# A change to a kernel

A Trainium2 kernel in raw Bass. Each change is traced through the code before it is run; then its result is given, and at the end why.

## The inputs

From the reference program:

~~~python
kernel_name = 'mk_decoder_preln_d2_seqx_r8_e7a213'
~~~

The reference program's inputs, by name, type and shape:

~~~text
x: float32 [2, 512, 128]
ctx_1024: float32 [2, 77, 128]
mask_BxSxS2_bk1: bool [2, 512, 77]
mask_Bx1x1xS2_if1: int32 [2, 1, 1, 77]
L0_attn_W_in: float32 [384, 128]
L0_attn_W_out: float32 [128, 128]
L0_attn_W_g1: float32 [128, 128]
L0_attn_W_g2: float32 [128, 128]
L0_attn_ln_w: float32 [128]
L0_xattn_Wq: float32 [128, 128]
L0_xattn_bq: float32 [128]
L0_xattn_Wk: float32 [128, 128]
L0_xattn_bk: float32 [128]
L0_xattn_Wv: float32 [128, 128]
L0_xattn_bv: float32 [128]
L0_xattn_Wo: float32 [128, 128]
L0_xattn_bo: float32 [128]
L0_ffn_Wr: float32 [128, 8]
L0_ffn_br: float32 [8]
L0_ffn_W1: float32 [8, 128, 256]
L0_ffn_W3: float32 [8, 128, 256]
L0_ffn_W2: float32 [8, 256, 128]
L1_attn_Wq: float32 [128, 128]
L1_attn_bq: float32 [128]
L1_attn_Wk: float32 [128, 128]
L1_attn_bk: float32 [128]
L1_attn_Wv: float32 [128, 128]
L1_attn_bv: float32 [128]
L1_xattn_Wq: float32 [128, 128]
L1_xattn_bq: float32 [128]
L1_xattn_Wk: float32 [128, 128]
L1_xattn_bk: float32 [128]
L1_xattn_Wv: float32 [128, 128]
L1_xattn_bv: float32 [128]
L1_xattn_Wo: float32 [128, 128]
L1_xattn_bo: float32 [128]
L1_ffn_Wr: float32 [128, 8]
L1_ffn_W1: float32 [8, 128, 512]
L1_ffn_b1: float32 [8, 512]
L1_ffn_W2: float32 [8, 512, 128]
L1_ffn_b2: float32 [8, 128]
~~~

## The kernel

This version passes the check below. Parts that the changes do not touch are left out, as marked.

~~~python
from collections import namedtuple
from contextlib import ExitStack
import numpy as np
import concourse.bass as bass
from concourse import mybir
ALU = mybir.AluOpType
ACT = mybir.ActivationFunctionType
AX = mybir.AxisListType
F32 = mybir.dt.float32
F32R = mybir.dt.float32r
BF16 = mybir.dt.bfloat16
U32 = mybir.dt.uint32
I32 = mybir.dt.int32
U8 = mybir.dt.uint8
B, S, D = 2, 512, 128
P = 128
TPB = S // P
NT = B * TPB
KEYS, H, HD = 77, 16, 8
HK = H * KEYS
GH = 4
NG = H // GH
GF = GH * HD
GK = GH * KEYS
NJ = 3
REST = GK - 2 * P
JROWS = [P, P, 2 * REST]
JCOL = ((0, GK + REST), (P, GK + REST + P), (2 * P, 2 * P))
NM = 2 * NJ
NBLK = 2 * NG + NG // 2
MKEYS = ((0, 25), (25, 51), (51, KEYS))
MC = len(MKEYS)
MN = 26
NPAIR = NT // 2
HV = H - GH
def parted(l, i):
    return l == 0 or i >= 3
def partings(g):
    return sum(parted(n // NT, n % NT) for n in range(g))
E0, I0 = 8, 256
C0 = I0 // P
E1, I1 = 8, 512
C1 = I1 // P
CAP = int(S / E1 * 1.25)
SLOTS = E1 * CAP
NY = SLOTS // P
YT_AT = [-(-P * (k + 1) // CAP) + 1 for k in range(NY)]
MIX = P + 2 * E1
DPT_ORDER = [(0, 0), (0, 1), (1, 0), (0, 2), (1, 1), (1, 2), (0, 3), (1, 3), (0, 4), (1, 4)]
DPT_EARLY = 2
LEVELS = 8
EPS = 1e-5
BIG = 1024.0
XSCALE = float(HD) ** -0.5
ASCALE = float(D) ** -0.5
LN_X, LN_X0, LN_X0E, LN_F0, LN_ATT, LN_X1, LN_F1, LN_F1E = range(8)
LN_AT = {kb: n for n, kb in enumerate([
    (LN_X, 0), (LN_X, 1), (LN_X0, 0), (LN_X0E, 0), (LN_X0, 1), (LN_X0E, 1), (LN_F0, 0), (LN_F0, 1),
    (LN_ATT, 0), (LN_X1, 0), (LN_ATT, 1), (LN_X1, 1), (LN_F1, 0), (LN_F1, 1), (LN_F1E, 1)])}
def rows(k, b):
    if k in (LN_X0, LN_X0E) or (b and k in (LN_F1, LN_F1E)):
        return b * TPB + (2 if k in (LN_X0E, LN_F1E) else 0), 2
    return b * TPB, TPB
def norm_before(k, b):
    k = {LN_F1E: LN_F1, LN_X0E: LN_X0}.get(k, k)
    return max([n + 1 for (_, bb), n in LN_AT.items() if bb == b and n < LN_AT[k, b]], default=0)
def x0_unit(u):
    return LN_X0E if u % 2 else LN_X0, u // 2
def queries(l, b):
    return NPAIR * l + b
O_BANK = (1, 3, 5, 6)
OUT_BANK = (0, 2, 5, 6)
def block_at(j, k):
    return NG * j + k if j < 2 else 2 * NG + k // 2
def mask_at(j, k):
    return 2 * j + k % 2
def pair_bank(p):
    return 3 if p == NPAIR - 1 else 6
UNITS = [(b, e) for b in range(B) for e in range(E0)]
def down_bank(i):
    return 6 if i == len(UNITS) - 1 else 4
LEVEL_BANK = ((5, 6), (7, 4))
LG_BANK, Q_BANK = (1, 7), (0, 2)
VREP_AT = (((3, 0), (1, 0), (2, 0)), ((6, 0), (6, 2 * P), (7, 0)))
A_TILES = ((0,), (1, 3), (2,))
A_COLS = (S, S, 2 * P)
A_PLACE = {0: (0, 0), 1: (1, 0), 3: (1, 3 * P), 2: (2, 0)}
A_BANK = ((5, 6, 5, 6, 5, 6, 5), (5, 6, 7, 5, 6, 4, 6))
def columns(*parts):
    at, out = 0, {}
    for name, n in parts:
        out[name] = (at, n)
        at += n
    return out, at
EARLY, EARLY_N = columns(("ident", P), ("win", 3 * D), ("wg1", D), ("wg2", D), ("wout", D), ("lnw", 1))
FIRST_N = P + 3 * D
GLA_MASK_N = P + (LEVELS - 1) * P // 2
WORK, WORK_N = columns(
# ... lines 99 to 106 left out
HALF, HALF_N = columns(("ident", P), ("below", P), ("ones", P), ("future", P), ("maskout", GH * MN))
FILL_START = 14
FILL_LEVELS = (2, 3)
FILL_GLA = (5, 4)
FILL_ROUTING = (6, 4, 3)
FILL_OTHER = 6
def program(nc, x, early, glamask, work, half, padmask, keymask, keyrows, ffn0, ffn1, out):
    ctx = ExitStack()
    with ctx:
        def sb(name, shape, dt=F32):
            return ctx.enter_context(nc.sbuf_tensor(name, shape, dt))
        X = sb("X", [P, NT, D])
        N = sb("N", [P, NT, D])
# ... lines 120 to 135 left out
        grstd = sb("grstd", [P, NT])
        def wk(name, lo=0, n=None):
            at, size = WORK[name]
            return work_sb[:, at + lo:at + (size if n is None else lo + n)]
        def ea(name, lo=0, n=None):
            at, size = EARLY[name]
            return early_sb[:, at + lo:at + (size if n is None else lo + n)]
        def hf(name, rows=P):
            at, size = HALF[name]
            return half_sb[0:rows, at:at + size].bitcast(BF16)
        def arena(name, cols):
            offset = -(-nc.sbuf_base // 32) * 32
            return sb(name, [P, cols]), offset
# ... lines 149 to 154 left out
        yT = region_a[:, ndp:ndp + nyt].rearrange("p (b n) -> p b n", b=B)
        yhi = nc.alloc_sbuf_tensor_at("yhi", [P, B, NY, D], F32R, offset=offset_a + 4 * (ndp + nyt))
        ylo = nc.alloc_sbuf_tensor_at("ylo", [P, B, NY, D], F32R, offset=offset_a + 4 * (ndp + 2 * nyt))
# ... lines 158 to 161 left out
        ffn1_sb = region_e[:, :].rearrange("p (e m i) -> p e m i", e=E1, m=2)
# ... lines 163 to 182 left out
        qT = sb("qT", [P, B, S])
# ... lines 184 to 197 left out
        wslot = sb("wslot", [P, B, NY])
# ... lines 199 to 215 left out
        h1 = region_d[:, nx:nx + nh].rearrange("p (i c n) -> p i c n", i=2, c=C1)
        vrep_sb = region_d[:, 0:B * NJ * 2 * D].rearrange("p (b j n) -> p b j n", b=B, j=NJ)
        banks = ctx.enter_context(nc.psum_tensor("banks", [P, 8, 512], F32))
        bank = [banks[:, i, :] for i in range(8)]
# ... lines 220 to 232 left out
        s = namedtuple("Signals", names)(*[ctx.enter_context(nc.semaphore(n)) for n in names])
# ... lines 234 to 237 left out
        ident = ea("ident")
        def total(level, b):
            if level == 0:
                return seq(decay, b)
            at = sum(NT * P >> i for i in range(1, level))
            n = S >> level
            return totals[:, at + b * n:at + (b + 1) * n]
        def totalled(level, b):
            return b * (LEVELS - 1) + level
        def rows_made(b, j, half_):
            return b * TPB * (1 + half_) + j + 1
        @block.sync
        def _(sp):
            sp.dma_start(X[:, 0:TPB, :], x[0].rearrange("(j p) d -> p j d", p=P)).then_inc(s.x_in0, 16)
            sp.dma_start(early_sb[:, 0:FIRST_N], early[:, 0:FIRST_N]).then_inc(s.early_in, 16)
            sp.dma_start(X[:, TPB:NT, :], x[1].rearrange("(j p) d -> p j d", p=P)).then_inc(s.x_in1, 16)
            sp.dma_start(early_sb[:, FIRST_N:], early[:, FIRST_N:]).then_inc(s.rest_in, 16)
            sp.dma_start(glam[:, 0:GLA_MASK_N], glamask).then_inc(s.glam_in, 16)
            sp.dma_start(work_sb[:, :], work).then_inc(s.work_in, 16)
            sp.wait_ge(s.work_in, 16)
            sp.dma_start(ffn0_sb[:, :, :, :], ffn0.rearrange("p (e m i) -> p e m i", e=E0, m=3)).then_inc(s.ffn0_in, 16)
            sp.wait_ge(s.gu, C0 * len(UNITS))
            sp.dma_start(ffn1_sb[:, :, :, :], ffn1.rearrange("p (e m i) -> p e m i", e=E1, m=2)).then_inc(s.ffn1_in, 16)
            for b in range(B):
                sp.wait_ge(s.final, b + 1)
                sp.dma_start(out[b].rearrange("(j p) d -> p j d", p=P),
                             X[:, b * TPB:(b + 1) * TPB, :]).then_inc(s.out_done, 16)
            sp.wait_ge(s.out_done, 16 * B)
        @block.gpsimd
        def _(pool):
            pool.memset(A, 0.0).then_inc(s.A_zero, 1)
            pool.wait_ge(s.early_in, 16)
            pool.wait_ge(s.rest_in, 16)
            pool.dma_start(half_sb[:, :], half).then_inc(s.half_in, 16)
            pool.dma_start(keymask_sb[:, :], keymask).then_inc(s.masks_in, 16)
            pool.dma_start(keyrows_sb[:, :, :], keyrows).then_inc(s.masks_in, 16)
            pool.wait_ge(s.x_in1, 16)
            pool.dma_start(padmask_sb[:, :], padmask).then_inc(s.masks_in, 16)
            pool.memset(minus[:, :], -1.0 / P).then_inc(s.minus, 1)
            for b in range(B):
                pool.wait_ge(s.f_ready, b + 1)
                for lv in range(1, LEVELS):
                    if lv > 1:
                        pool.wait_ge(s.tot_step, totalled(lv - 1, b))
                    t = total(lv - 1, b).rearrange("p (n two) -> p n two", two=2)
                    pool.tensor_tensor(total(lv, b), t[:, :, 0], t[:, :, 1], ALU.mult).then_inc(s.tot_step, 1)
            for lv in range(1, LEVELS):
                for b in range(B):
# ... lines 286 to 293 left out
                    right = t[:, :, 1].rearrange("p (n one) -> p n one", one=1).broadcast_to([P, S // (2 * seg), seg])
                    pool.tensor_tensor(kv, kv, right, ALU.mult).then_inc(s.ks_step, 1)
            pool.wait_ge(s.work_in, 16)
            pool.wait_ge(s.kT_ready, 1)
            def key_blocks(l, b):
                pool.tensor_tensor(
                    kblk[:, l, b, :].rearrange("p (h k) -> p h k", h=GH),
                    kT[:, l, b * KEYS:(b + 1) * KEYS].rearrange("p (one k) -> p one k", one=1).broadcast_to([P, GH, KEYS]),
                    wk("headmask").rearrange("p (h one) -> p h one", one=1).broadcast_to([P, GH, KEYS]), ALU.mult).then_inc(s.kblk_ready, 1)
            def values(l, b):
                pool.wait_ge(s.vr_kept, NJ * (b + 1))
                m = wk("summask") if l == 0 else rowm1[:, b, :, :].rearrange("p m f -> p (m f)")
                pool.tensor_tensor(
                    vblk[:, l, b, :, :].rearrange("p j (g f) -> p j g f", g=NG // 2),
                    vrep_sb[:, b, :, l * D:(l + 1) * D].rearrange("p j (g f) -> p j g f", g=NG // 2),
                    m.rearrange("p (j one f) -> p j one f", j=NJ, one=1).broadcast_to([P, NJ, NG // 2, 2 * GF]), ALU.mult).then_inc(s.vb_ready, 1)
            for l in range(2):
                for b in range(B):
                    key_blocks(l, b)
            values(0, 0)
            def add_bias(l, b):
                pool.wait_ge(s.bo_ready, 1)
                pool.wait_ge(s.normed, TPB * (LN_AT[LN_X1 if l else LN_X0E, b] + 1))
                xs = X[:, b * TPB:(b + 1) * TPB, :]
                bo = wk("bo1" if l else "bo0").rearrange("p (one d) -> p one d", one=1).broadcast_to([P, TPB, D])
                pool.tensor_tensor(xs, xs, bo, ALU.add).then_inc(s.x_bias, 1)
            def attention(b):
                pool.wait_ge(s.a_max, b + 1)
                pool.partition_all_reduce(gmax[:, b:b + 1], amax[:, b, 3:4], P, bass.bass_isa.ReduceOp.max).then_inc(s.a_gmax, 1)
                pool.wait_ge(s.a_sum, b + 1)
                pool.partition_all_reduce(gsum[:, b:b + 1], asum[:, b, 3:4], P, bass.bass_isa.ReduceOp.add).then_inc(s.a_gsum, 1)
            pool.dma_start(whi[:, :, :], ffn0.rearrange("p (e m i) -> p e (m i)", e=E0, m=3)[:, :, 0:2 * I0]).then_inc(s.w_hi, 16)
            add_bias(0, 0)
# ... lines 327 to 342 left out
            add_bias(1, 1)
            pool.tensor_copy(mix[:, :, 0:P], ident.rearrange("p (one c) -> p one c", one=1).broadcast_to([P, NT, P])).then_inc(s.mix, 1)
            for n, (b, t, m) in enumerate(((0, 0, TPB), (1, 0, 2), (1, 2, 2))):
                pool.wait_ge(s.n_hi, n + 1)
# ... lines 347 to 349 left out
        def _(act):
            def ln_rstd(k, b):
                i = LN_AT[k, b]
                moments, logvar, rstd = moments2[:, i % 2], logvar2[:, i % 2], rstd2[:, i % 2]
                act.wait_ge(s.moments, i + 1)
                if i >= 2:
                    act.wait_ge(s.normed, TPB * (i - 1))
                n = rows(k, b)[1]
                act.activation(logvar[:, 0:n], moments[:, 0:n, 1], ACT.Ln, bias=tiny[:, 0:1]).then_inc(s.logvar, 1)
                act.wait_ge(s.logvar, i + 1)
                act.activation(rstd[:, 0:n], logvar[:, 0:n], ACT.Exp, scale=-0.5).then_inc(s.rstd, 1)
            def ln_out(k, b):
                act.wait_ge(s.turned, LN_AT[k, b] + 1)
                if k == LN_F0:
                    act.copy(xhi[:, b, :], bank[7][:, :]).then_inc(s.x_hi, 1)
                t, n = rows(k, b)
                act.copy(nT[:, t * P:(t + n) * P], bank[7][:, 0:n * P]).then_inc(s.nT, 1)
# ... lines 367 to 388 left out
            def value_rows(b, js):
                for j in js:
                    k, at = VREP_AT[b][j]
                    act.wait_ge(s.vrep, NJ * b + max(i for i in range(NJ) if VREP_AT[b][i][0] == k) + 1)
                    act.copy(vrep_sb[:, b, j, :], bank[k][:, at:at + 2 * D]).then_inc(s.vr_kept, 1)
# ... lines 394 to 403 left out
            def gla_rstd(u):
                act.wait_ge(s.g_moments, u + 1)
                act.activation(glogvar[:, 2 * u:2 * u + 2], gmoments[:, 2 * u:2 * u + 2, 1], ACT.Ln, bias=tiny[:, 0:1]).then_inc(s.g_logvar, 1)
                act.wait_ge(s.g_logvar, u + 1)
                act.activation(grstd[:, 2 * u:2 * u + 2], glogvar[:, 2 * u:2 * u + 2], ACT.Exp, scale=-0.5).then_inc(s.g_rstd, 1)
            def gla_turned(u):
                act.wait_ge(s.og_T, u + 1)
                act.copy(pair(g1T, u), bank[4][:, 0:2 * P]).then_inc(s.ogT_ready, 1)
            def query0(u):
                act.wait_ge(s.q_mm, u + 1)
                if u == 0:
                    act.wait_ge(s.bq_scaled, 1)
                act.activation(qT[:, u // 2, (u % 2) * 2 * P:(u % 2 + 1) * 2 * P], bank[7 if u else 0][:, 0:2 * P], ACT.Identity,
                               bias=bqs[:, 0:1], scale=XSCALE).then_inc(s.xq_ready, 1)
            def norm_hi(k, b):
                act.wait_ge(s.normed, TPB * (LN_AT[k, b] + 1))
                t, n = rows(k, b)
                act.copy(xhi[:, b, (t % TPB) * P:(t % TPB + n) * P], N[:, t:t + n, :].rearrange("p j d -> p (j d)")).then_inc(s.n_hi, 1)
            def query1(b):
                act.wait_ge(s.q_mm, queries(1, b) + 1)
                act.wait_ge(s.score, TPB * (b + 1))
                act.activation(qT[:, b, :], bank[7 if b else 5][:, :], ACT.Identity, bias=bqs[:, 1:2], scale=XSCALE).then_inc(s.xq_ready, 1)
            def turned_probs(l, i, j):
                g = l * NT + i
                buf, t, r = g // 2 % 2, g % 2, JROWS[j]
                if t == 0 and j == 0 and g // 2 >= 2:
                    act.wait_ge(s.pv, g // 2 - 1)
                act.wait_ge(s.pT, NJ * g + j + 1)
                at, n = block_at(j, 0), NG if j < 2 else NG // 2
                act.copy(ptT[buf][0:r, at:at + n, t, :],
                         bank[4 + (NJ * g + j) % 2][0:r, 0:n * P].rearrange("p (c q) -> p c q", c=n)).then_inc(s.pT_ready, 1)
            def inverse(n):
                act.wait_ge(s.pv, n + 1)
                act.activation(logsum[:, :], bank[pair_bank(n % NPAIR)][:, 2 * P:4 * P], ACT.Ln).then_inc(s.log_r, 1)
                act.wait_ge(s.log_r, n + 1)
                if n:
                    act.wait_ge(s.heads_r, n)
                act.activation(rsum[:, :], logsum[:, :], ACT.Exp, scale=-1.0).then_inc(s.rsum_r, 1)
# ... lines 442 to 459 left out
            def router_exp(b):
                cf = coef[:, b * TPB:(b + 1) * TPB, :]
                act.wait_ge(s.b_shift, b + 1)
                act.activation(cf, cf, ACT.Exp).then_inc(s.b_exp, 1)
            def probs_exp(l, i):
                g = l * NT + i
                act.wait_ge(s.probs_ready, g + 1)
                n = (HV if parted(l, i) else H) * KEYS
                act.activation(probs[:, g % 2, 0:n], probs[:, g % 2, 0:n], ACT.Exp).then_inc(s.exp_ready, 1)
            def last_heads(l, i):
                g = l * NT + i
                act.wait_ge(s.rmax, g + 1)
                if g >= 2:
                    act.wait_ge(s.pT, NJ * (g - 1))
                for h in range(GH):
                    last = act.activation(probs[:, g % 2, (HV + h) * KEYS:(HV + h + 1) * KEYS], bank[NG - 1][:, h * KEYS:(h + 1) * KEYS],
                                          ACT.Exp, bias=rowmax[:, g % 2, HV + h:HV + h + 1])
                last.then_inc(s.high, 1)
# ... lines 478 to 595 left out
            def dispatched(b, halves):
                for hf_ in halves:
                    act.wait_ge(s.xd, 2 * b + hf_ + 1)
                    act.copy(xd[:, 4 * hf_:4 * hf_ + 4, b, :],
                             bank[6 * b + hf_][:, 0:4 * CAP].rearrange("p (e c) -> p e c", e=4)).then_inc(s.xd_ready, 1)
            ln_rstd(LN_F1, 1)
            ln_rstd(LN_F1E, 1)
# ... lines 603 to 607 left out
            def turned_slots(n):
                b, k = DPT_ORDER[n]
                act.wait_ge(s.dpT, n + 1)
                act.copy(dpT[:, b, k, :, :].rearrange("p (m j) c -> p m (j c)", m=2), banks[:, 0:2, 0:2 * MIX]).then_inc(s.dpT_ready, 1)
            dispatched(0, (0, 1))
            turned_slots(0)
            dispatched(1, (0,))
            turned_slots(1)
            for it in range(E1):
                for c in (2, 3):
                    act.wait_ge(s.h_mm, 2 * it + 2)
                    if it >= 2 and c == 2:
                        act.wait_ge(s.y_mm, it - 1)
                    last = act.activation(h1[:, it % 2, c, :], bank[3][:, (c % 2) * B * CAP:(c % 2 + 1) * B * CAP], ACT.Relu,
                                          bias=wk("b1", it * C1 + c, 1))
                last.then_inc(s.h_act, 1)
                if it == 0:
                    dispatched(1, (1,))
                turned_slots(it + DPT_EARLY)
            for b in range(B):
                act.wait_ge(s.comb, b + 1)
                act.copy(qT[:, b, :], bank[6 + b][:, :]).then_inc(s.out_T, 1)
        @block.vector
        def _(dve):
            def ln_stats(k, b, src):
                i = LN_AT[k, b]
                if i >= 2:
                    dve.wait_ge(s.normed, TPB * (i - 1))
                t, n = rows(k, b)
                for j in range(n):
                    last = dve.bn_stats(stats2[:, i % 2, j, :], src[:, t + j, :])
                last.then_inc(s.stats, 1)
            def ln_aggregate(k, b):
                i = LN_AT[k, b]
                stats, moments = stats2[:, i % 2], moments2[:, i % 2]
                n = rows(k, b)[1]
                dve.wait_ge(s.stats, i + 1)
                for j in range(n):
                    last = dve.bn_aggr(moments[:, j, :], stats[:, j, :])
                last.then_inc(s.moments, 1)
            def ln_moments(k, b, src):
                ln_stats(k, b, src)
                ln_aggregate(k, b)
            def ln_norm(k, b, src):
                i = LN_AT[k, b]
                moments, rstd = moments2[:, i % 2], rstd2[:, i % 2]
                dve.wait_ge(s.rstd, i + 1)
                if norm_before(k, b):
                    dve.wait_ge(s.turned, norm_before(k, b))
                t, n = rows(k, b)
                for j in range(n):
                    dve.tensor_scalar(N[:, t + j, :], src[:, t + j, :], moments[:, j, 0:1],
                                      rstd[:, j:j + 1], ALU.subtract, ALU.mult).then_inc(s.normed, TPB // n)
            def ln(k, b, src):
                ln_moments(k, b, src)
                ln_norm(k, b, src)
# ... lines 664 to 673 left out
            for b in range(B):
                dve.wait_ge(s.p_v, b + 1)
                dve.tensor_copy(seq(v, b), bank[3][:, :]).then_inc(s.v_ready, 1)
                dve.wait_ge(s.sigq, b + 1)
                dve.tensor_tensor(seq(qp, b), bank[Q_BANK[b]][:, :], seq(sig, b), ALU.mult).then_inc(s.q_ready, 1)
            dve.wait_ge(s.glam_in, 16)
            dve.wait_ge(s.A_zero, 1)
            for lv in range(LEVELS):
                for b in range(B):
                    i = B * lv + b
                    dve.wait_ge(s.level_mm, i + 1)
                    if lv == 0:
                        dve.wait_ge(s.f_ready, b + 1)
                        dve.tensor_tensor(seq(qp, b), seq(qp, b), seq(decay, b), ALU.mult).then_inc(s.qp_step, 1)
                    else:
                        seg = 1 << (lv - 1)
# ... lines 690 to 694 left out
                        left = left.rearrange("p (n one) -> p n one", one=1).broadcast_to([P, S // (2 * seg), seg])
                        dve.tensor_tensor(qv, qv, left, ALU.mult).then_inc(s.qp_step, 1)
                    if lv:
                        dve.wait_ge(s.level_kept, i - B + 1)
# ... lines 699 to 710 left out
                if lv == 3:
                    dve.wait_ge(s.w_mm, 1)
                    dve.tensor_tensor(woutc[:, :], wln[:, :], bank[2][:, 2 * D:3 * D], ALU.add).then_inc(s.w_c, 1)
            dve.wait_ge(s.bo_mm, 1)
            bo = work_sb[:, WORK["bo0"][0]:WORK["bo0"][0] + 2 * D]
            dve.tensor_tensor(bo, bo, bank[3][:, 0:2 * D], ALU.add).then_inc(s.bo_ready, 1)
            for c in range(3):
                for b in range(B):
# ... lines 719 to 731 left out
            def key_masks():
                dve.tensor_scalar(keep1[:, :, :], keyrows_sb[:, :, :], 0.0, None, ALU.not_equal).then_inc(s.rowm, 1)
                dve.tensor_scalar(maskrow[:, :], keymask_sb[:, :], 0.0, -1e18, ALU.is_equal, ALU.mult).then_inc(s.maskrow, 1)
                dve.wait_ge(s.rowm, 1)
                for b in range(B):
                    dve.tensor_tensor(
                        rowm1[:, b, :, :], wk("summask").rearrange("p (j f) -> p j f", j=NM),
                        keep1[:, b, :].rearrange("p (j one) -> p j one", one=1).broadcast_to([P, NM, GF]),
                        ALU.mult).then_inc(s.rowm, 1)
            def gated(u):
                dve.wait_ge(s.o_ready, u + 1)
                dve.wait_ge(s.gate_ready, u // 2 + 1)
                dve.tensor_tensor(pair(og, u), bank[O_BANK[u]][:, 0:2 * P], pair(gate, u), ALU.mult).then_inc(s.og_ready, 1)
            def gla_moments(u):
                dve.wait_ge(s.og_ready, u + 1)
                for t in (2 * u, 2 * u + 1):
                    last = dve.bn_stats(gstats[:, t, :], tile(og, t))
                last.then_inc(s.g_stats, 1)
                dve.wait_ge(s.g_stats, u + 1)
                for t in (2 * u, 2 * u + 1):
                    last = dve.bn_aggr(gmoments[:, t, :], gstats[:, t, :])
                last.then_inc(s.g_moments, 1)
            def add_gla(u):
                dve.wait_ge(s.p_out, u + 1)
                dve.wait_ge(s.g_rstd, u + 1)
                for j in range(2):
                    t = 2 * u + j
                    last = dve.scalar_tensor_tensor(out=X[:, t, :], in0=bank[OUT_BANK[u]][:, j * P:(j + 1) * P],
                                                    scalar=grstd[:, t:t + 1], in1=X[:, t, :], op0=ALU.mult, op1=ALU.add)
                last.then_inc(s.x_gla, 1)
            def x0_moments(u):
                dve.wait_ge(s.x_gla, u + 1)
                ln_moments(*x0_unit(u), X)
# ... lines 765 to 776 left out
            def router(k, b):
# ... lines 778 to 781 left out
                if k == 0:
                    dve.tensor_tensor(logits[:, tb, :], lg, wk("br0").rearrange("p (one e) -> p one e", one=1).broadcast_to([P, TPB, E0]),
                                      ALU.add).then_inc(s.logit, 1)
                    dve.wait_ge(s.logit, b + 1)
                    lg = logits[:, tb, :]
# ... lines 787 to 804 left out
            def softmax_two(b):
                tb = slice(b * TPB, (b + 1) * TPB)
                dve.wait_ge(s.ediff, b + 1)
                dve.tensor_scalar(two[:, 2, tb], two[:, 1, tb], 1.0, None, ALU.add).then_inc(s.one, 1)
                dve.wait_ge(s.one, b + 1)
                dve.reciprocal(two[:, 0, tb], two[:, 2, tb]).then_inc(s.w1, 1)
                dve.wait_ge(s.w1, b + 1)
                dve.tensor_tensor(two[:, 2, tb], two[:, 0, tb], two[:, 1, tb], ALU.mult).then_inc(s.w2, 1)
                dve.wait_ge(s.w2, b + 1)
                for r, w in ((0, 0), (1, 2)):
# ... lines 815 to 817 left out
                dve.wait_ge(s.coef_p, b + 1)
                dve.tensor_tensor(coef[:, tb, :], sel[:, 0, tb, :], sel[:, 1, tb, :], ALU.add).then_inc(s.coef, 1)
            def chosen(b):
                tb = slice(b * TPB, (b + 1) * TPB)
                dve.tensor_tensor(selh[:, tb, :], sel[:, 0, tb, :], sel[:, 1, tb, :], ALU.add).then_inc(s.selh, 1)
            def softmax_all(b):
                tb = slice(b * TPB, (b + 1) * TPB)
                dve.wait_ge(s.b_exp, b + 1)
                dve.tensor_reduce(two[:, 0, tb], coef[:, tb, :], AX.X, ALU.add).then_inc(s.b_sum, 1)
                dve.wait_ge(s.b_sum, b + 1)
                dve.reciprocal(two[:, 1, tb], two[:, 0, tb]).then_inc(s.b_rec, 1)
                dve.wait_ge(s.b_rec, b + 1)
                dve.tensor_tensor(coef[:, tb, :], coef[:, tb, :], two[:, 1, tb].rearrange("p (j one) -> p j one", one=1).broadcast_to([P, TPB, E1]),
                                  ALU.mult).then_inc(s.b_prob, 1)
            def coef_parts(b):
                tb = slice(b * TPB, (b + 1) * TPB)
                dve.wait_ge(s.b_prob, b + 1)
                dve.tensor_copy(mix[:, tb, P:P + E1], coef[:, tb, :]).then_inc(s.c_hi, 1)
                dve.wait_ge(s.c_hi, b + 1)
                dve.tensor_tensor(mix[:, tb, P + E1:MIX], coef[:, tb, :], mix[:, tb, P:P + E1], ALU.subtract).then_inc(s.c_lo, 1)
            def slot_weight(n):
                b, k = DPT_ORDER[n]
                dve.wait_ge(s.dpT_ready, n + 1)
                if n >= 2:
                    dve.wait_ge(s.w_slot, n - 1)
                dve.tensor_tensor(wpart[:, n % 2, :, :], dpT[:, b, k, :, P:MIX],
                                  wk("slotof", k * 2 * E1, 2 * E1).rearrange("p (one e) -> p one e", one=1).broadcast_to([P, TPB, 2 * E1]),
                                  ALU.mult).then_inc(s.w_part, 1)
                dve.wait_ge(s.w_part, n + 1)
                dve.tensor_reduce(wslot[:, b, k:k + 1], wpart[:, n % 2, :, :].rearrange("p j e -> p (j e)"), AX.X, ALU.add).then_inc(s.w_slot, 1)
            def weighted_rows(k):
                dve.wait_ge(s.yt, k + 1)
                for b in range(B):
                    dve.wait_ge(s.w_slot, DPT_ORDER.index((b, k)) + 1)
                    dve.tensor_scalar(yhi[:, b, k, :], bank[5][:, b * D:(b + 1) * D], wslot[:, b, k:k + 1], None, ALU.mult).then_inc(s.y_hi, 1)
                    dve.wait_ge(s.y_hi, B * k + b + 1)
                    dve.scalar_tensor_tensor(out=ylo[:, b, k, :], in0=bank[5][:, b * D:(b + 1) * D], scalar=wslot[:, b, k:k + 1],
                                             in1=yhi[:, b, k, :], op0=ALU.mult, op1=ALU.subtract).then_inc(s.y_lo, 1)
            def slots_of(b):
                tb = slice(b * TPB, (b + 1) * TPB)
                dve.wait_ge(s.pos, b + 1)
                dve.wait_ge(s.selh, b + 1)
                dve.scalar_tensor_tensor(out=slot[:, tb, :], in0=selh[:, tb, :], scalar=-BIG,
                                         in1=bank[4][:, 0:TPB * E1].rearrange("p (j e) -> p j e", j=TPB),
                                         op0=ALU.mult, op1=ALU.add).then_inc(s.slot, 1)
            def dispatch_rows(b, tiles, experts=(0, E1)):
                dve.wait_ge(s.slot, b + 1)
                lo, hi = experts
                for j in range(b * TPB + tiles[0], b * TPB + tiles[1]):
                    dve.tensor_tensor(disp[:, j, lo:hi, :],
                                      wk("slots").rearrange("p (one c) -> p one c", one=1).broadcast_to([P, hi - lo, CAP]),
                                      slot[:, j, lo:hi].rearrange("p (e one) -> p e one", one=1).broadcast_to([P, hi - lo, CAP]),
                                      ALU.is_equal).then_inc(s.disp, 1)
            def attention(b, part):
                if part == 0:
                    dve.wait_ge(s.a_v, b + 1)
                    dve.tensor_tensor(av_sb[:, b * TPB:(b + 1) * TPB, :], bank[A_BANK[b][2]][:, :].rearrange("p (j d) -> p j d", j=TPB),
                                      wk("abv").rearrange("p (one d) -> p one d", one=1).broadcast_to([P, TPB, D]),
                                      ALU.add).then_inc(s.av_ready, 1)
                elif part == 1:
                    for k, n in enumerate(A_COLS):
# ... lines 879 to 882 left out
                elif part == 2:
                    dve.wait_ge(s.a_exp, 3 * b + 3)
                    dve.tensor_reduce(asum[:, b, 3:4], asum[:, b, 0:3], AX.X, ALU.add).then_inc(s.a_sum, 1)
                else:
                    dve.wait_ge(s.a_gsum, b + 1)
# ... lines 888 to 891 left out
                    dve.scalar_tensor_tensor(out=xs, in0=bank[A_BANK[b][6]][:, :], scalar=rtot[:, b:b + 1], in1=xs,
                                             op0=ALU.mult, op1=ALU.add).then_inc(s.x_att, 1)
            def heads(l, p):
                n = l * NPAIR + p
                dve.wait_ge(s.rsum_r, n + 1)
                if n >= 2:
                    dve.wait_ge(s.wo, n - 1)
                dve.tensor_tensor(headsT[:, n % 2, :], bank[pair_bank(p)][:, 0:2 * P], rsum[:, :], ALU.mult).then_inc(s.heads_r, 1)
            def residual(l, p):
                n = l * NPAIR + p
                dve.wait_ge(s.wo, n + 1)
                dve.wait_ge(s.x_bias, B * l + 2 * p // TPB + 1)
                xs = X[:, 2 * p:2 * p + 2, :].rearrange("p j d -> p (j d)")
                dve.tensor_tensor(xs, xs, bank[7][:, 0:2 * P], ALU.add).then_inc(s.x_res, 1)
            def cross(l):
                for i in range(NT + 2):
# ... lines 908 to 911 left out
                    if i < NT:
# ... lines 913 to 927 left out
                        dve.tensor_tensor(
                            probs[:, g % 2, 0:m * GK].rearrange("p (m h k) -> p m h k", m=m, h=GH), sc[:, 0:m],
                            mx[:, 0:m].rearrange("p m (h one) -> p m h one", one=1).broadcast_to([P, m, GH, KEYS]),
                            ALU.add).then_inc(s.probs_ready, 1)
                    if 5 <= i < NT and i % 2:
                        residual(l, (i - 5) // 2)
# ... lines 934 to 971 left out
            for i in range(len(UNITS) + 1):
                if i < len(UNITS):
                    for c in range(C0):
                        u = C0 * i + c
                        dve.wait_ge(s.act, u + 1)
                        if i >= 2:
                            dve.wait_ge(s.down, i - 1)
                        dve.tensor_tensor(hid[:, i % 2, c, :], bank[2 * (u % 2) + 1][:, :], gact[:, u % 2, :], ALU.mult).then_inc(s.hid, 1)
                        if (i, c) == (0, 1):
                            dve.wait_ge(s.x_res, NPAIR)
# ... lines 982 to 1037 left out
            softmax_all(1)
            coef_parts(1)
            for n in range(DPT_EARLY):
                slot_weight(n)
            for it in range(E1 + 2):
                if it < E1:
                    dve.wait_ge(s.h_mm, 2 * it + 1)
                    if it >= 2:
                        dve.wait_ge(s.y_mm, it - 1)
                    for c in range(2):
                        last = dve.tensor_scalar(h1[:, it % 2, c, :], bank[2][:, c * B * CAP:(c + 1) * B * CAP],
                                                 wk("b1", it * C1 + c, 1), 0.0, ALU.add, ALU.max)
                    last.then_inc(s.h_dve, 1)
                if 1 <= it <= E1:
                    slot_weight(it - 1 + DPT_EARLY)
                for k in range(NY):
                    if YT_AT[k] == it:
                        weighted_rows(k)
                if 1 <= it <= E1:
                    e = it - 1
                    dve.wait_ge(s.y_mm, e + 1)
                    dve.tensor_scalar(yT[:, :, e * CAP:(e + 1) * CAP], bank[4][:, 0:B * CAP].rearrange("p (b c) -> p b c", b=B),
                                      wk("b2", e, 1), None, ALU.add).then_inc(s.y_ready, 1)
            for b in range(B):
                dve.wait_ge(s.out_rows, b + 1)
                xs = X[:, b * TPB:(b + 1) * TPB, :].rearrange("p j d -> p (j d)")
                dve.tensor_tensor(xs, xs, bank[b][:, :], ALU.add).then_inc(s.final, 1)
        @block.tensor
        def _(pe):
            def mm(o, l, r, start=True, stop=True, **kw):
                return pe.matmul(o, lhsT=l, rhs=r, start=start, stop=stop, **kw)
            def warm(n, o):
                for _ in range(n):
                    mm(o[:, 0:512], hf("ident"), half_sb[:, 0:512].bitcast(BF16))
            def ln(k, b, residuals=0):
                i = LN_AT[k, b]
                if i:
                    pe.wait_ge(s.nT, i)
                if residuals:
                    pe.wait_ge(s.x_res, residuals)
                t, n = rows(k, b)
                for j in range(n):
                    pe.wait_ge(s.normed, TPB * i + (j + 1) * TPB // n)
                    last = pe.transpose(bank[7][:, j * P:(j + 1) * P], N[:, t + j, :], ident)
                last.then_inc(s.turned, 1)
            def turned(k, b):
                pe.wait_ge(s.nT, LN_AT[k, b] + 1)
# ... lines 1085 to 1188 left out
            def gla_turn(u):
                pe.wait_ge(s.level_kept, B * LEVELS)
                pe.wait_ge(s.og_ready, u + 1)
                if u:
                    pe.wait_ge(s.ogT_ready, u)
                for j in range(2):
                    last = pe.transpose(bank[4][:, j * P:(j + 1) * P], tile(og, 2 * u + j), ident)
                last.then_inc(s.og_T, 1)
            def gla_out(u):
                pe.wait_ge(s.ogT_ready, u + 1)
                pe.wait_ge(s.state_ready, 3 * B)
                pe.wait_ge(s.w_c, 1)
                for j in range(2):
                    last = mm(bank[OUT_BANK[u]][:, j * P:(j + 1) * P], tile(g1T, 2 * u + j), woutc[:, :])
                last.then_inc(s.p_out, 1)
            def query0(u):
                turned(*x0_unit(u))
                if u == 2:
                    pe.wait_ge(s.vr_kept, NJ * B)
                mm(bank[7 if u else 0][:, 0:2 * P], wk("wq0"), pair(nT, u)).then_inc(s.q_mm, 1)
            def query1(b):
                turned(LN_X1, b)
                mm(bank[7 if b else 5][:, :], wk("wq1"), seq(nT, b)).then_inc(s.q_mm, 1)
            def router(l, b):
                turned(LN_F1 if l else LN_F0, b)
                for j in range(TPB):
                    last = mm(bank[4 + b][:, j * E0:(j + 1) * E0], tile(nT, b * TPB + j), wk(f"wr{l}"))
                last.then_inc(s.r_mm, 1)
# ... lines 1217 to 1317 left out
            def project(l, p):
                n = l * NPAIR + p
                pe.wait_ge(s.heads_r, n + 1)
                if n:
                    pe.wait_ge(s.x_res, n)
                pe.wait_ge(s.xq_ready, queries(1, B) if l else queries(1, 0))
                pe.wait_ge(s.nT, LN_AT[LN_X1 if l else LN_X0E, 1] + 1 + (p >= 2))
                for t in range(2):
                    last = mm(bank[7][:, t * P:(t + 1) * P], headsT[:, n % 2, t * P:(t + 1) * P], wk(f"wo{l}"))
                last.then_inc(s.wo, 1)
# ... lines 1328 to 1401 left out
            def positions(b):
                pe.wait_ge(s.selh, b + 1)
                for j in range(TPB):
                    for i in range(j + 1):
                        last = mm(bank[4][:, j * E1:(j + 1) * E1], hf("below") if i == j else hf("ones"), selh[:, b * TPB + i, :],
                                  start=(i == 0), stop=(i == j))
                last.then_inc(s.pos, 1)
# ... lines 1409 to 1482 left out
            def dispatch(b, tiles, halves=(0, 1)):
                for j in range(*tiles):
                    t = b * TPB + j
                    pe.wait_ge(s.n_lo, 1 if b == 0 else 2 + j // 2)
                    pe.wait_ge(s.disp, rows_made(b, j, halves[-1]))
                    for half_ in halves:
                        for part in (xhi, xlo):
                            last = mm(bank[6 * b + half_][:, 0:4 * CAP], tile(part[:, b, :], j),
                                      disp[:, t, 4 * half_:4 * half_ + 4, :].rearrange("p e c -> p (e c)"),
                                      start=(j == 0 and part is xhi), stop=(j == TPB - 1 and part is xlo))
                        if j == TPB - 1:
                            last.then_inc(s.xd, 1)
            def turn_slots(n):
                b, k = DPT_ORDER[n]
                if n == 0:
                    pe.wait_ge(s.mix, 1)
                else:
                    pe.wait_ge(s.dpT_ready, n)
                pe.wait_ge(s.c_lo, b + 1)
                for j in range(TPB):
                    t = b * TPB + j
                    last = mm(bank[j // 2][:, (j % 2) * MIX:(j % 2 + 1) * MIX],
                              disp[:, t, :, :].rearrange("p e c -> p (e c)")[:, k * P:(k + 1) * P], mix[:, t, :])
                last.then_inc(s.dpT, 1)
            def combine(b, k):
                pe.wait_ge(s.dpT_ready, DPT_ORDER.index((b, k)) + 1)
                for y, ready in ((yhi, s.y_hi), (ylo, s.y_lo)):
                    pe.wait_ge(ready, B * k + b + 1)
                    last = mm(bank[6 + b][:, :].rearrange("p (j t) -> p j t", j=TPB), y[:, b, k, :], dpT[:, b, k, :, 0:P],
                              start=(k == 0 and y is yhi), stop=(k == NY - 1 and y is ylo))
                if k == NY - 1:
                    last.then_inc(s.comb, 1)
# ... lines 1515 to 1531 left out
            for it in range(E1 + 2):
                if it < E1:
                    if it % 4 == 0:
                        pe.wait_ge(s.xd_ready, 2 * B - 1 + it // 4)
                    for c in range(C1):
                        if it and c == 0:
                            pe.wait_ge(s.h_dve, it)
                        if it and c == 2:
                            pe.wait_ge(s.h_act, it)
                        last = mm(bank[2 + c // 2][:, (c % 2) * B * CAP:(c % 2 + 1) * B * CAP], ffn1_sb[:, it, 0, c * P:(c + 1) * P],
                                  xd[:, it, :, :].rearrange("p b c -> p (b c)"))
                        if c % 2:
                            last.then_inc(s.h_mm, 1)
                    if it == 0:
                        dispatch(1, (2, TPB), (1,))
                if it < E1:
                    turn_slots(it + DPT_EARLY)
                for k in range(NY):
                    if YT_AT[k] == it:
                        pe.wait_ge(s.y_ready, it - 1)
                        if k:
                            pe.wait_ge(s.y_lo, B * k)
                        for b in range(B):
                            last = pe.transpose(bank[5][:, b * D:(b + 1) * D], yT[:, b, k * P:(k + 1) * P], ident)
                        last.then_inc(s.yt, 1)
                if 1 <= it <= E1:
                    e = it - 1
                    pe.wait_ge(s.h_dve, it)
                    pe.wait_ge(s.h_act, it)
                    if e:
                        pe.wait_ge(s.y_ready, e)
                    for c in range(C1):
                        last = mm(bank[4][:, 0:B * CAP], ffn1_sb[:, e, 1, c * P:(c + 1) * P], h1[:, e % 2, c, :],
                                  start=(c == 0), stop=(c == C1 - 1))
                    last.then_inc(s.y_mm, 1)
                for k in range(NY):
                    if YT_AT[k] == it:
                        for b in range(B):
                            combine(b, k)
            for b in range(B):
                pe.wait_ge(s.out_T, b + 1)
                for j in range(TPB):
                    last = pe.transpose(bank[b][:, j * P:(j + 1) * P], qT[:, b, j * P:(j + 1) * P], ident)
                last.then_inc(s.out_rows, 1)
def key_groups(a):
    out = np.zeros((NG, GF, MC) + a.shape[1:], a.dtype)
    for c, (lo, hi) in enumerate(MKEYS):
        out[:, 0:hi - lo, c] = a[lo:hi]
    return out.reshape(P, -1)
def constants():
    r = np.arange(P)
    levels = [np.eye(P, dtype=np.float32)]
    for lv in range(1, LEVELS):
        seg = 1 << (lv - 1)
        query = r[r // seg % 2 == 1]
        levels.append((r[:, None] // seg + 1 == query[None, :] // seg).astype(np.float32))
    head = (r[:, None] % GF // HD == np.arange(GH)[None, :]).astype(np.float32)
    rows = np.zeros((P, NM, GH, HD), np.float32)
# ... lines 1590 to 1595 left out
    both = lambda n, base=0.0: np.broadcast_to(np.arange(n, dtype=np.float32) + np.float32(base), (P, n))
    half = np.zeros((P, HALF_N), np.float32)
    def put(name, a):
        at, n = HALF[name]
        half[:a.shape[0], at:at + n] = a
# ... lines 1601 to 1604 left out
    put("maskout", np.tile(-1e18 * np.eye(GF, MN), (NG, GH)))
    return np.concatenate(levels, 1), head, rows.reshape(P, -1), both, (half.view(np.uint32) >> 16).astype(np.uint16)
def kernel(**a):
# ... lines 1608 to 1610 left out
    levels, head, rows, both, half = constants()
    row = lambda v: np.broadcast_to(v.reshape(1, -1), (P, v.size))
    col = lambda v: v.reshape(P, 1)
    def pack(index, total, values):
        out = np.zeros((P, total), np.float32)
        for name, (at, n) in index.items():
            out[:, at:at + n] = values[name]
        return out
# ... lines 1619 to 1621 left out
    ctxT = [np.tile(a["ctx_1024"][b].T, (1, 3)) for b in range(B)]
    work = pack(WORK, WORK_N, {
# ... lines 1624 to 1635 left out
        "slotof": np.tile((np.arange(SLOTS).reshape(NY, P).T[:, :, None] // CAP == np.arange(E1)), (1, 1, 2)).reshape(P, -1)})
# ... lines 1637 to 1648 left out
    args = [nc.dram_tensor(f"in_{n}", v.shape, mybir.dt.from_np(v.dtype), kind="ExternalInput").ap() for n, v in arrays.items()]
    out = nc.dram_tensor("out", (B, S, D), F32, kind="ExternalOutput").ap()
# ... lines 1651 to 1654 left out
~~~

## The check

Each version is built for the chip and then run in the instruction-level simulator with its race detector on. The run must end, and the outputs must be finite and agree with the reference within bounds. A version can fail by a data race, a semaphore race, a deadlock, NaN or inf, wrong values, a read of memory that it has not written, or a refusal by the build. The simulator fills memory that was never written with NaN and refuses most reads of bytes that still belong to an earlier tile.

## Change 1, to the kernel above

~~~diff
--- before.py
+++ after.py
@@ -48,6 +48,12 @@
 MIX = P + 2 * E1
 DPT_ORDER = [(0, 0), (0, 1), (1, 0), (0, 2), (1, 1), (1, 2), (0, 3), (1, 3), (0, 4), (1, 4)]
 DPT_EARLY = 2
+def y_bank(e):
+    return 2 if e == E1 - 1 else 4
+SPLIT_AT = 3
+YT_BANK = ((5, 5), (5, 5), (5, 5), (5, 4), (3, 2))
+END_BANK = (0, 1, 5, 3)
+HALF_S = S // 2
 LEVELS = 8
 EPS = 1e-5
 BIG = 1024.0
@@ -258,11 +264,12 @@
             sp.dma_start(ffn0_sb[:, :, :, :], ffn0.rearrange("p (e m i) -> p e m i", e=E0, m=3)).then_inc(s.ffn0_in, 16)
             sp.wait_ge(s.gu, C0 * len(UNITS))
             sp.dma_start(ffn1_sb[:, :, :, :], ffn1.rearrange("p (e m i) -> p e m i", e=E1, m=2)).then_inc(s.ffn1_in, 16)
-            for b in range(B):
-                sp.wait_ge(s.final, b + 1)
-                sp.dma_start(out[b].rearrange("(j p) d -> p j d", p=P),
-                             X[:, b * TPB:(b + 1) * TPB, :]).then_inc(s.out_done, 16)
-            sp.wait_ge(s.out_done, 16 * B)
+            for u in range(2 * B):
+                j = u % 2 * 2
+                sp.wait_ge(s.final, u + 1)
+                sp.dma_start(out[u // 2].rearrange("(j p) d -> p j d", p=P)[:, j:j + 2, :],
+                             X[:, 2 * u:2 * u + 2, :]).then_inc(s.out_done, 16)
+            sp.wait_ge(s.out_done, 16 * 2 * B)
         @block.gpsimd
         def _(pool):
             pool.memset(A, 0.0).then_inc(s.A_zero, 1)
@@ -624,9 +631,15 @@
                 if it == 0:
                     dispatched(1, (1,))
                 turned_slots(it + DPT_EARLY)
-            for b in range(B):
+            for k in range(SPLIT_AT, NY):
+                for b in range(B):
+                    act.wait_ge(s.yt, B * k + b + 1)
+                    act.wait_ge(s.w_slot, DPT_ORDER.index((b, k)) + 1)
+                    act.mul(yhi[:, b, k, :], bank[YT_BANK[k][b]][:, b * D:(b + 1) * D], wslot[:, b, k:k + 1]).then_inc(s.y_hi, 1)
+            for u in range(2 * B):
+                b, half_ = u // 2, slice(u % 2 * HALF_S, (u % 2 + 1) * HALF_S)
                 act.wait_ge(s.comb, b + 1)
-                act.copy(qT[:, b, :], bank[6 + b][:, :]).then_inc(s.out_T, 1)
+                act.copy(qT[:, b, half_], bank[6 + b][:, half_]).then_inc(s.out_T, 1)
         @block.vector
         def _(dve):
             def ln_stats(k, b, src):
@@ -846,12 +859,14 @@
                 dve.wait_ge(s.w_part, n + 1)
                 dve.tensor_reduce(wslot[:, b, k:k + 1], wpart[:, n % 2, :, :].rearrange("p j e -> p (j e)"), AX.X, ALU.add).then_inc(s.w_slot, 1)
             def weighted_rows(k):
-                dve.wait_ge(s.yt, k + 1)
                 for b in range(B):
+                    y = bank[YT_BANK[k][b]][:, b * D:(b + 1) * D]
+                    dve.wait_ge(s.yt, B * (k + 1) if k < SPLIT_AT else B * k + b + 1)
                     dve.wait_ge(s.w_slot, DPT_ORDER.index((b, k)) + 1)
-                    dve.tensor_scalar(yhi[:, b, k, :], bank[5][:, b * D:(b + 1) * D], wslot[:, b, k:k + 1], None, ALU.mult).then_inc(s.y_hi, 1)
+                    if k < SPLIT_AT:
+                        dve.tensor_scalar(yhi[:, b, k, :], y, wslot[:, b, k:k + 1], None, ALU.mult).then_inc(s.y_hi, 1)
                     dve.wait_ge(s.y_hi, B * k + b + 1)
-                    dve.scalar_tensor_tensor(out=ylo[:, b, k, :], in0=bank[5][:, b * D:(b + 1) * D], scalar=wslot[:, b, k:k + 1],
+                    dve.scalar_tensor_tensor(out=ylo[:, b, k, :], in0=y, scalar=wslot[:, b, k:k + 1],
                                              in1=yhi[:, b, k, :], op0=ALU.mult, op1=ALU.subtract).then_inc(s.y_lo, 1)
             def slots_of(b):
                 tb = slice(b * TPB, (b + 1) * TPB)
@@ -1050,18 +1065,21 @@
                     last.then_inc(s.h_dve, 1)
                 if 1 <= it <= E1:
                     slot_weight(it - 1 + DPT_EARLY)
-                for k in range(NY):
+                for k in range(SPLIT_AT):
                     if YT_AT[k] == it:
                         weighted_rows(k)
                 if 1 <= it <= E1:
                     e = it - 1
                     dve.wait_ge(s.y_mm, e + 1)
-                    dve.tensor_scalar(yT[:, :, e * CAP:(e + 1) * CAP], bank[4][:, 0:B * CAP].rearrange("p (b c) -> p b c", b=B),
+                    dve.tensor_scalar(yT[:, :, e * CAP:(e + 1) * CAP], bank[y_bank(e)][:, 0:B * CAP].rearrange("p (b c) -> p b c", b=B),
                                       wk("b2", e, 1), None, ALU.add).then_inc(s.y_ready, 1)
-            for b in range(B):
-                dve.wait_ge(s.out_rows, b + 1)
-                xs = X[:, b * TPB:(b + 1) * TPB, :].rearrange("p j d -> p (j d)")
-                dve.tensor_tensor(xs, xs, bank[b][:, :], ALU.add).then_inc(s.final, 1)
+                for k in range(SPLIT_AT, NY):
+                    if YT_AT[k] == it:
+                        weighted_rows(k)
+            for u in range(2 * B):
+                dve.wait_ge(s.out_rows, u + 1)
+                xs = X[:, 2 * u:2 * u + 2, :].rearrange("p j d -> p (j d)")
+                dve.tensor_tensor(xs, xs, bank[END_BANK[u]][:, 0:2 * P], ALU.add).then_inc(s.final, 1)
         @block.tensor
         def _(pe):
             def mm(o, l, r, start=True, stop=True, **kw):
@@ -1546,32 +1564,39 @@
                         dispatch(1, (2, TPB), (1,))
                 if it < E1:
                     turn_slots(it + DPT_EARLY)
-                for k in range(NY):
-                    if YT_AT[k] == it:
-                        pe.wait_ge(s.y_ready, it - 1)
-                        if k:
-                            pe.wait_ge(s.y_lo, B * k)
-                        for b in range(B):
-                            last = pe.transpose(bank[5][:, b * D:(b + 1) * D], yT[:, b, k * P:(k + 1) * P], ident)
-                        last.then_inc(s.yt, 1)
+                def slots_turned():
+                    for k in range(NY):
+                        if YT_AT[k] == it:
+                            pe.wait_ge(s.y_ready, it - 1)
+                            if 0 < k <= SPLIT_AT:
+                                pe.wait_ge(s.y_lo, B * k)
+                            for b in range(B):
+                                pe.transpose(bank[YT_BANK[k][b]][:, b * D:(b + 1) * D], yT[:, b, k * P:(k + 1) * P], ident).then_inc(s.yt, 1)
+                if it != E1:
+                    slots_turned()
                 if 1 <= it <= E1:
                     e = it - 1
                     pe.wait_ge(s.h_dve, it)
                     pe.wait_ge(s.h_act, it)
-                    if e:
+                    if 0 < e < E1 - 1:
                         pe.wait_ge(s.y_ready, e)
                     for c in range(C1):
-                        last = mm(bank[4][:, 0:B * CAP], ffn1_sb[:, e, 1, c * P:(c + 1) * P], h1[:, e % 2, c, :],
+                        last = mm(bank[y_bank(e)][:, 0:B * CAP], ffn1_sb[:, e, 1, c * P:(c + 1) * P], h1[:, e % 2, c, :],
                                   start=(c == 0), stop=(c == C1 - 1))
                     last.then_inc(s.y_mm, 1)
+                if it == E1:
+                    slots_turned()
                 for k in range(NY):
-                    if YT_AT[k] == it:
+                    if it == YT_AT[k] < E1:
                         for b in range(B):
                             combine(b, k)
-            for b in range(B):
-                pe.wait_ge(s.out_T, b + 1)
-                for j in range(TPB):
-                    last = pe.transpose(bank[b][:, j * P:(j + 1) * P], qT[:, b, j * P:(j + 1) * P], ident)
+            for k in range(SPLIT_AT, NY):
+                for b in range(B):
+                    combine(b, k)
+            for u in range(2 * B):
+                pe.wait_ge(s.out_T, u + 1)
+                for j in range(2):
+                    last = pe.transpose(bank[END_BANK[u]][:, j * P:(j + 1) * P], qT[:, u // 2, (u % 2 * 2 + j) * P:(u % 2 * 2 + j + 1) * P], ident)
                 last.then_inc(s.out_rows, 1)
 def key_groups(a):
     out = np.zeros((NG, GF, MC) + a.shape[1:], a.dtype)
~~~

### Trace

1. The hunks in order.
- Constants: `y_bank(e)` (2 for e = 7, else 4), `SPLIT_AT = 3`, `YT_BANK`, `END_BANK = (0, 1, 5, 3)`, `HALF_S = 256`.
- SP: four output DMAs of two tiles each, on `final` and `out_done`.
- ACT: `act.mul` writes `yhi` for k = 3, 4 (waits `yt`, `w_slot`, increments `y_hi`), and the `qT` copies go by halves (`out_T` reaches 4).
- DVE `weighted_rows`: per-b banks, a `yt` count per transpose, `yhi` only for k < 3.
- DVE loop: k = 3, 4 move behind the `yT` write, which reads `bank[y_bank(e)]`; the final adds become four of 256 columns.
- PE: `slots_turned()` sits before or after the y matmuls, `yt` rises per transpose, y goes to `y_bank(e)`, combines for k = 3, 4 follow the loop, and the last transposes come in four units.

2. Numbers. CAP = 80, SLOTS = 640, NY = 5. `YT_AT` is 3, 5, 6, 8, 9. The DVE and PE loops run it = 0..9. `it == YT_AT[k] < E1` combines k = 0, 1, 2 inside at it = 3, 5, 6. The later loop does k = 3, 4. Each k is combined once, with start at k = 0 and stop at k = 4.

3. PE bank 4 over the y matmuls. e = 1..6 wait `y_ready` ≥ e, so DVE has read e - 1. For e = 7, `0 < e < E1 - 1` drops the wait, but the target is bank 2. Who last used bank 2? Hidden columns c = 0, 1 of it = 7, read by DVE and counted in `h_dve` = 8; PE at it = 8 does `pe.wait_ge(s.h_dve, it)` with 8. Bank 2 is free, both for bytes and for the bank collision of the Trainium skill's PSUM page.

4. Transposes at it = 3 (k = 0): wait `y_ready` 2, which covers 160 columns, and 128 are needed. Bank 5, `yt` = 1, 2. DVE waits `B * (k + 1)` = 2 before it reads either half, so PE is not writing bank 5 meanwhile. k = 1 waits `y_lo` 2 and k = 2 waits `y_lo` 4, at `yt` 4 and 6. The columns needed are 256 of 320 and 384 of 400. Closed.

5. it = 8, k = 3, after the e = 7 matmuls. Waits: `y_ready` 7 (560 columns, 512 needed) and `y_lo` 6. b = 0 goes to bank 5, free since `y_lo` 6 follows the last reads of k = 2. b = 1 goes to bank 4, columns 128:256; its last reader was e = 6, counted in `y_ready` 7. Could DVE read bank 4 for e = 7 at that time? No, it reads bank 2. `yt` becomes 7, then 8.

6. it = 9, k = 4: waits `y_ready` 8, no `y_lo`. b = 0 goes to bank 3: last read by ACT for c = 2, 3 of it = 7, `h_act` 8, awaited by PE at it = 8. b = 1 goes to bank 2: the e = 7 sum was read by DVE, and `y_ready` 8 follows that read. The missing `y_lo` wait guards nothing, since k = 3 sits in banks 5 and 4. `yt` becomes 9, 10.

7. ACT against DVE on one bank. ACT (k = 3, b = 0) waits `yt` 7 and reads bank 5; DVE waits `y_hi` 7 before `ylo` reads bank 5. The same pairs are bank 4 / `y_hi` 8, bank 3 / 9, bank 2 / 10. ACT runs ahead only into another bank. DVE is behind it, and its earlier read of bank 2 (e = 7) precedes `yt` 9. No two engines share a bank at once.

8. Is `y_hi` with two writers a semaphore race? DVE makes increments 1..6, ACT 7..10. ACT's first needs `yt` 7, which PE issues after `y_lo` ≥ 6, which DVE issues after waiting `y_hi` ≥ 6. PE's combine(1, 2) waits on 6 at it = 6, before it issues `yt` 7. Hence every wait up to 6 is met by DVE's increments and the ACT increments are strictly later. Closed.

9. Is `wslot` ready for ACT? `w_slot` index for (0,3), (1,3), (0,4), (1,4) is 6..9, so waits are 7, 8, 9, 10. DVE makes the tenth at it = 8, `slot_weight(9)`, before it needs any ACT product. `slot_weight(9)` needs `dpT_ready` 10, made by ACT at it = 7, before its new loop.

10. Deadlock. DVE at it = 8 waits `y_mm` 8; PE gives it after `h_dve` 8 and `h_act` 8, both made at it = 7. DVE writes `y_ready` 8, then does `weighted_rows(3)` on `yt` 7, `y_hi` 7. PE reaches `yt` 7 without needing anything from that. At it = 9 PE needs `y_ready` 8, which the moved loop places before `weighted_rows(3)`. Then k = 4, then combines. ACT's order 3, 4 matches. No cycle.

11. Legality of `act.mul(yhi, PSUM, wslot[P,1])`. The Trainium skill's ScalarE page gives scale as an immediate or a `[128,1]` pointer operand, PSUM reads are allowed, and the destination is SBUF of 4-byte elements. The `wslot` column is F32 by the default of `sb`. Whether the builder's `mul` takes an access pattern is not stated; it amounts to an activation with scale. The value y*w rounded to F32R is complemented by `ylo` = y*w - yhi, so the split stays accurate.

12. Aliased bytes under `yhi`. ACT now writes part of it, but its `yt` wait carries, through PE's `y_lo` wait, all of DVE's order up to k = 2. DVE's later waits in that loop concern only `h_mm`, `y_mm`, `dpT_ready`, `yt`, `y_hi` and its own counts, so no needed edge is dropped.

13. Tail. After combine(0,4) `comb` = 1, ACT copies bank 6 columns 0:256 and 256:512 while PE may write bank 7; bank 7 is read on `comb` 2. PE's u = 0, 1 write banks 0 and 1: last read by `turned_slots(9)`, `dpT_ready` 10, awaited in combine(1,4). u = 2 writes bank 5: combine(0,3) waited `y_hi` 7 and `y_lo` 7. u = 3 writes bank 3: combine(0,4) waited 9 and 9. All free.

14. Indices. u = 3: `qT[:, 1, (2 + j) * P]`, result in bank 3 columns 0:256, added into `X[:, 6:8]`, and DMA to `out[1]` tiles 2, 3 on `final` 4. u = 0 gives `X[:, 0:2]`, `out[0]` tiles 0, 1. Shapes are 256 against 256. `out_done` ends at 64 = 16 * 4. The DMA of one pair and the add on the next touch disjoint columns.

15. Weighing. Nothing found fails. The riskiest new access is the k = 4 transpose into bank 2 without a `y_lo` wait, closed by `pe.wait_ge(s.y_ready, it - 1)` with 8, and for bank 3 by `h_act` 8. The residue is the builder's acceptance of the `act.mul` scale operand. The forecast is a pass.

Verdict before the run: it passes the check (chance of passing: 93 in 100).

### Result

The version passed the check.

## Why change 1 passed

A near version failed with a data race:

~~~text
PsumBankConflict: PSUM bank conflict (core 0): DVE READ(banks) and the earlier PE WRITE(banks) both use PSUM bank 5, partitions 0-31, and nothing orders them: the earlier instruction is PE instruction #1296 and engine DVE is only synchronized with PE instructions through #1295.
Prior Instruction I-3733 :  PE Matmult out=[dt.float32@banks_set+2688:[[4096, 128], [1, 128]]] in=[dt.float32@early_sb_set:[[897, 128], [1, 128]], dt.float32@region_a_set+6400:[[12032, 128], [1, 128]]] start_tensor_calc=True stop_tensor_calc=True is_transpose=True tile_size=(128, 128) tile_position=(0, 0)  update:S[yt]++1
[cut]
~~~

From that version to this one:

~~~diff
--- before.py
+++ after.py
@@ -862,5 +862,5 @@
                 for b in range(B):
                     y = bank[YT_BANK[k][b]][:, b * D:(b + 1) * D]
-                    dve.wait_ge(s.yt, B * k + b + 1)
+                    dve.wait_ge(s.yt, B * (k + 1) if k < SPLIT_AT else B * k + b + 1)
                     dve.wait_ge(s.w_slot, DPT_ORDER.index((b, k)) + 1)
                     if k < SPLIT_AT:
~~~

The weakest place is PSUM bank 5 for k = 0, 1, 2, where `YT_BANK` puts both halves in one bank and PE now increments `yt` after each transpose. After `yt` = 2k + 1, PE can still be writing columns 128:256 of bank 5. The line that holds DVE back is `dve.wait_ge(s.yt, B * (k + 1) if k < SPLIT_AT else B * k + b + 1)`: 2, 4 and 6 for both halves.

The near version waited `B * k + b + 1`, so 1, 3 or 5 before the b = 0 read. Its message names a PE transpose that increments `yt` at `banks_set+2688`, which is 5 * 512 + 128: the b = 1 half. DVE is synchronized only through the PE instruction before it. The DVE reader is likely the b = 0 `tensor_scalar` into `yhi`; the message does not name it.

For k = 3 and 4 the halves are in banks 5 and 4, then 3 and 2, so one count per half suffices. The deciding rule is the PSUM page's: two engines may not access one bank and quadrant at once, even at disjoint columns. The message applies the same rule by bank and partitions. Collision on a chip was not run.

The trace in hindsight. The forecast was right. Step 4 decided it: DVE "waits `B * (k + 1)` = 2 before it reads either half", exactly the line whose loss made the near version fail. Steps 5 to 7 cover the split banks, with `yt` 7 to 10 matched to banks 5, 4, 3 and 2. Step 11 left open whether the builder's `mul` takes `wslot[:, b, k:k + 1]`; the build and the simulator run settle that it does, and that its values stay within the bounds. Step 12 speaks of aliased bytes under `yhi`, whose allocation lines are partly left out.

To carry over. When a semaphore that was incremented once after several PE writes is incremented per write, recount each reader's wait: where the writes share a PSUM bank and quadrant and PE does not wait for the read before its next write, a reader on another engine must wait for the last of them, even if it reads only the first one's columns.
